# A change to a kernel

A Trainium2 kernel in raw Bass. Each change is traced through the code before it is run; then its result is given, and at the end why.

## The inputs

From the reference program:

~~~python
kernel_name = 'mk_lm_tower_d1_tok_ids1024_r4_ac8eb6'
~~~

The reference program's inputs, by name, type and shape:

~~~text
x: int32 [2, 2048]
L0_tok_emb: float32 [8000, 256]
L0_tok_wq: float32 [256, 256]
L0_tok_bq: float32 [256]
L0_tok_wk: float32 [256, 256]
L0_tok_bk: float32 [256]
L0_tok_wv: float32 [256, 256]
L0_tok_bv: float32 [256]
L0_tok_wo: float32 [256, 256]
L0_tok_bo: float32 [256]
L0_attn_f_in_w: float32 [1024, 256]
L0_attn_f_conv_w: float32 [512, 4]
L0_attn_f_conv_b: float32 [512]
L0_attn_f_xproj_w: float32 [48, 512]
L0_attn_f_dt_w: float32 [512, 16]
L0_attn_f_dt_b: float32 [512]
L0_attn_f_A_log: float32 [512, 16]
L0_attn_f_D: float32 [512]
L0_attn_f_out_w: float32 [256, 512]
L0_attn_b_in_w: float32 [1024, 256]
L0_attn_b_conv_w: float32 [512, 4]
L0_attn_b_conv_b: float32 [512]
L0_attn_b_xproj_w: float32 [48, 512]
L0_attn_b_dt_w: float32 [512, 16]
L0_attn_b_dt_b: float32 [512]
L0_attn_b_A_log: float32 [512, 16]
L0_attn_b_D: float32 [512]
L0_attn_b_out_w: float32 [256, 512]
L0_ffn_U1: float32 [256, 64]
L0_ffn_V1: float32 [64, 1024]
L0_ffn_b1: float32 [1024]
L0_ffn_U2: float32 [1024, 64]
L0_ffn_V2: float32 [64, 256]
L0_ffn_b2: float32 [256]
~~~

## The kernel

This version passes the check below. Parts that the changes do not touch are left out, as marked.

~~~python
import concourse.bass as bass
from concourse import mybir
from contextlib import ExitStack, contextmanager
import numpy as np
FP32 = mybir.dt.float32
BF16 = mybir.dt.bfloat16
I32 = mybir.dt.int32
U32 = mybir.dt.uint32
ALU = mybir.AluOpType
ACT = mybir.ActivationFunctionType
AX = mybir.AxisListType
P = 128
B, S, D = 2, 2048, 256
T = B * S
VOCAB = 8000
H, DK = 16, 16
HG = 4
G = B * H // HG
PARTS = 3
Q_PART = [0, 0, 1, 1, 0, 2, 1]
K_PART = [0, 1, 0, 1, 2, 0, 2]
KQ = DK * len(Q_PART)
KQM = KQ + PARTS
CH = 512
NC = S // CH
NT = S // P
KD = D // P
VW = 32
LN_EPS = 1e-5
DI, DS, DC, R = 512, 16, 4, 16
ND = DI // P
TC = 1024
X_B, X_C, X_DT = 0, 32, 64
X_BC = (X_B, X_C)
XPW = X_DT + R
FF, RK = 1024, 64
TWO_BF16_ONES = float(np.array([0x3F803F80], np.uint32).view(np.float32)[0])
ONE = 1
@contextmanager
def semaphores(nc):
    taken = []
    def sem(name, start=ONE):
        taken.append(nc.alloc_semaphore(name=name))
        if start:
            nc.sync.sem_inc(taken[-1], start)
        return taken[-1]
    yield sem
    nc.clear_and_free_semaphores(taken)
    nc.all_engine_barrier()
def identity(pool, tile, cleared, done):
    pool.memset(tile, 0.0).then_inc(cleared, 1)
    pool.wait_ge(cleared, ONE + 1)
    pool.affine_select(out=tile, in_=tile, compare_op=ALU.not_equal, fill=1.0, base=0,
                       pattern=[[-1, tile.shape[1]]], channel_multiplier=1).then_inc(done, 1)
def embed_and_project(nc, sem, x, emb, weights, biases, q_scr, k_scr, v_all):
    with ExitStack() as ctx:
        def sb(name, shape, dt):
            return ctx.enter_context(nc.sbuf_tensor(name, shape, dt))
        def pb(name, shape, dt):
            return ctx.enter_context(nc.psum_tensor(name, shape, dt))
        ident = sb("p_ident", [P, P], FP32)
# ... lines 62 to 69 left out
        rows = sb("p_rows", [P, 2, 4, D], FP32)
# ... lines 71 to 73 left out
        parts = [sb(f"p_parts{n}", [P, 2, PARTS, KD, CH], BF16) for n in "qk"]
# ... lines 75 to 78 left out
        w_in = sem("w_in")
        cleared, ident_ok = sem("p_cleared"), sem("p_ident_ok")
# ... lines 81 to 90 left out
        stored = [[sem(f"{n}_stored{p}") for p in range(2)] for n in "qk"]
# ... lines 92 to 96 left out
        with nc.Block() as block:
            @block.sync
            def _(sp):
                sp.dma_start(ids_i[:, :], x.rearrange("b (n p) -> (b n) p", p=P)).then_inc(ids_in, 16)
                for w, src in zip(w_sb, weights):
                    sp.dma_start(w[:, :, :], src.rearrange("(k p) n -> p k n", p=P)).then_inc(w_in, 16)
                for bc, src in zip(b_col, biases):
                    sp.dma_start(bc[:, :], src.rearrange("(k p) -> p k", p=P),
                                 allow_slow_non_contiguous=True).then_inc(w_in, 16)
                sp.dma_start(bv_row[:, :], biases[2].partition_broadcast(P)).then_inc(w_in, 16)
                for b, c, n, buf in chunks(sp):
                    for a, scr in enumerate((q_scr, k_scr)):
                        sp.wait_ge(parts_ok[a], ONE + n + 1)
                        for i in range(PARTS):
                            dst = scr[i, bass.ds(b, 1), :, bass.ds(c * CH, CH)].rearrange("b (k p) s -> p (b k) s", p=P)
                            sp.dma_start(dst, parts[a][:, buf, i]).then_inc(stored[a][buf], 16)
                for a in range(2):
                    for buf in range(2):
                        sp.wait_ge(stored[a][buf], ONE + 16 * PARTS * B * NC // 2)
            @block.gpsimd
            def _(pool):
                identity(nc.gpsimd, ident[:, :], cleared, ident_ok)
                for b, c, n, buf in chunks(pool):
                    pool.wait_ge(rows_free, ONE + n + 1)
                    pool.wait_ge(ids_ok, ONE + 1)
                    nc.gpsimd.tensor_copy(ids_c[:, buf], ids_t[:, bass.ds(n * 4, 4)]).then_inc(ids_copied, 1)
                    pool.wait_ge(ids_copied, ONE + n + 1)
                    pool.nop(nofuse=True)
                    for t in range(4):
                        nc.gpsimd.indirect_dma_start(
                            rows[:, buf, t], None, emb,
                            bass.IndirectOffsetOnAxis(ids_c[:, buf, t:t + 1], 0)).then_inc(rows_in[buf], 16)
            @block.tensor
            def _(pe):
# ... lines 131 to 162 left out
            def _(act):
                act.wait_ge(w_in, ONE + 96)
                for b, c, n, buf in chunks(act):
                    act.wait_ge(ht_ps, ONE + n + 1)
                    nc.scalar.activation(hT[:, buf], ps_t[:, :, :], ACT.Copy).then_inc(ht_ok, 1)
                    for a in range(2):
                        act.wait_ge(mm_done[a], ONE + n + 1)
                        act.wait_ge(parts_ok[a], ONE + n)
                        for m in range(KD):
                            nc.scalar.activation(full[a][:, m], ps_qk[a][:, m], ACT.Identity,
                                                 bias=b_col[a][:, m:m + 1]).then_inc(full_ok[a], 1)
            @block.vector
            def _(dve):
# ... lines 176 to 185 left out
                dve.wait_ge(w_in, ONE + 96)
                for b, c, n, buf in chunks(dve):
                    for a in range(2):
                        dve.wait_ge(full_ok[a], ONE + KD * n + KD)
                        dve.wait_ge(stored[a][buf], ONE + (n - buf) * 8 * PARTS)
                        part = [parts[a][:, buf, i] for i in range(PARTS)]
                        done = (n * 2 + a) * 3
                        nc.vector.tensor_copy(part[0], full[a][:, :, :]).then_inc(step, 1)
                        dve.wait_ge(step, ONE + done + 1)
                        nc.vector.tensor_tensor(rest[:, :, :], full[a][:, :, :], part[0], ALU.subtract).then_inc(step, 1)
                        dve.wait_ge(step, ONE + done + 2)
                        nc.vector.tensor_copy(part[1], rest[:, :, :]).then_inc(step, 1)
                        dve.wait_ge(step, ONE + done + 3)
                        nc.vector.tensor_tensor(part[2], rest[:, :, :], part[1], ALU.subtract).then_inc(parts_ok[a], 1)
                        dve.wait_ge(parts_ok[a], ONE + n + 1)
                    dve.wait_ge(v_mm, ONE + n + 1)
                    for g in range(H // HG):
                        cols = slice(g * HG * DK, (g + 1) * HG * DK)
                        last = nc.vector.tensor_tensor(
                            v_all[:, bass.ds(b, 1), g, bass.ds(c * 4, 4)].rearrange("p b t d -> p (b t) d"),
# ... lines 206 to 212 stand in the diff
        def pb(name, shape, dt):
            return ctx.enter_context(nc.psum_tensor(name, shape, dt))
        k_st = sb("a_k", [P, 2, HG, S], BF16)
        q_st = sb("a_q", [P, 2, NC, HG, CH], BF16)
        v_st = sb("a_v", [P, 2, NT, HG, VW], FP32)
        probs = sb("a_probs", [P, 2, HG, CH], FP32)
        o_sb = sb("a_o", [P, 2, CH], FP32)
        ident = sb("a_ident", [P, P], BF16)
        NM = HG * NC
        mx = sb("a_mx", [P, NM, NC], FP32)
        neg = sb("a_neg", [P, NM], FP32)
        neg_rest = sb("a_neg_rest", [P, NM], FP32)
        neg_parts = sb("a_neg_parts", [P, PARTS, NM], BF16)
        neg_rows = sb("a_neg_rows", [PARTS * NM, P], BF16)
# ... lines 227 to 233 stand in the diff
        v_staged = sem("v_staged")
        scored = sem("scored")
        exped = sem("exped")
# ... lines 237 to 244 left out
        BLK = NM * NC
# ... lines 246 to 253 left out
        def groups(eng, body):
            with eng.Fori(0, (G - 2) // 2) as i:
                for buf in range(2):
                    body(i * 2 + buf, buf, False)
            body(G - 2, 0, False)
            body(G - 1, 1, True)
# ... lines 260 to 270 stand in the diff
                                    sp.dma_start(dst[:, h], rows).then_inc(loaded[buf][h], 16)
                                else:
                                    sp.dma_start(dst[:, :, h], rows.rearrange("d (c s) -> d c s", s=CH)
                                                 ).then_inc(loaded[buf][h], 16)
                def store_neg(m, buf, c):
                    sp.wait_ge(neg_t, ONE + m + 1)
                    for i in range(PARTS):
                        dst = q_st[KQ + i:KQ + i + 1, buf, bass.ds(c, 1)].rearrange("a c h (s n) -> a (c h s) n", n=P)
# ... lines 279 to 286 stand in the diff
                def body(g, buf, last):
                    with sp.Fori(1, NC) as c:
                        store_neg(g * NC + c, buf, c)
                    if not last:
                        store_neg(g * NC + NC, 1 - buf, 0)
                        if not (isinstance(g, int) and g == G - 2):
                            sp.wait_ge(scored, ONE + (g + 1) * NC * NT * 2)
                            load(g + 2, buf)
                groups(sp, body)
            @block.gpsimd
            def _(pool):
                nc.gpsimd.memset(v_st[:, :, :, :, :], 0.0).then_inc(consts, 1)
                pool.wait_ge(consts, ONE + 1)
                nc.gpsimd.memset(v_st[:, :, :, :, DK:DK + 1], 1.0).then_inc(consts, 1)
# ... lines 301 to 306 stand in the diff
                        v_st[:, buf, :, :, 0:DK],
                        v_all.rearrange("p b g t (h d) -> p (b g) t h d", d=DK)[:, bass.ds(g, 1)]
# ... lines 309 to 334 left out
            def _(pe):
                def max_blocks(m, buf, c, first, end, loads=None):
                    for i in range(first, end):
                        h, st, tc = i // 16, i // 4 % 4, i % 4
                        if i % 16 == 0 and loads is not None:
                            pe.wait_ge(loaded[buf][h], ONE + loads)
                        before = item(i) - 3
                        if before == NEG:
                            pe.wait_ge(neg_t, ONE + m)
                        elif before > NEG:
                            pe.wait_ge(m_maxed, ONE + m * BLK + before + 2)
                        elif before >= 0:
                            pe.wait_ge(m_maxed, ONE + m * BLK + before + 3)
                        else:
                            pe.wait_ge(m_maxed, ONE + m * BLK + (1, 2, 0)[i])
                        nc.tensor.matmul(bank(i), q_st[0:KQ, buf, bass.ds(c, 1), h, st * P:(st + 1) * P].rearrange("p c n -> p (c n)"),
                                         k_st[0:KQ, buf, h, tc * CH:(tc + 1) * CH],
                                         start=True, stop=True).then_inc(m_scored, 1)
# ... lines 353 to 363 left out
                def chunk(g, buf, c, first, m_buf, m_c, with_neg):
# ... lines 365 to 373 left out
                    for t in range(NT):
                        maximum()
                        for half in range(2):
                            pe.wait_ge(exped, ONE + e * NT * 2 + t * 2 + half + 1)
# ... lines 378 to 385 left out
                        if with_neg and t == 3:
                            if m_buf is None:
                                transpose_neg(e + 1, G * NC * BLK + 2)
                            else:
                                transpose_neg(e + 1, (e + AHEAD) * BLK + NEG)
                        maximum()
                        if t > 0 or not first:
                            pe.wait_ge(exped, ONE + e * NT * 2 + t * 2 + 2)
                            if t == 1:
                                pe.wait_ge(o_copied, ONE + e)
# ... lines 396 to 405 stand in the diff
                    chunk(g, buf, 0, True, buf, AHEAD, True)
                    with pe.Fori(1, NC - AHEAD) as c:
# ... lines 408 to 419 left out
            def _(act):
                def copy_neg(m):
                    act.wait_ge(neg_ps, ONE + m + 1)
                    act.wait_ge(neg_in, ONE + 16 * PARTS * m)
                    nc.scalar.activation(neg_rows[:, :], ps_n, ACT.Copy).then_inc(neg_t, 1)
                def copy_out(g, c, e):
                    act.wait_ge(pv_done, ONE + NT * e)
                    act.wait_ge(o_stored, ONE + 16 * HG * (e - 1))
                    nc.scalar.activation(o_sb[:, 0], ps_o[:, :], ACT.Copy).then_inc(o_copied, 1)
# ... lines 429 to 432 left out
                def chunk(g, c, first, with_neg):
                    e = g * NC + c
                    for t in range(NT):
# ... lines 436 to 439 left out
                        for half in range(2):
                            act.wait_ge(scored, ONE + e * NT * 2 + t * 2 + half + 1)
                            nc.scalar.activation(probs[:, t % 2, 2 * half:2 * half + 2], ps_s[half][:, :, :], ACT.Exp,
                                                 scale=float(DK) ** -0.5).then_inc(exped, 1)
# ... lines 444 to 449 stand in the diff
                    with act.Fori(1, NC - 1 if last else NC) as c:
                        chunk(g, c, False, True)
                    if last:
                        chunk(g, NC - 1, False, False)
# ... lines 454 to 459 stand in the diff
                    for i in range(BLK):
                        dve.wait_ge(m_scored, ONE + m * BLK + i + 1)
                        if i == 0:
                            dve.wait_ge(neg_ok, ONE + m)
                        nc.vector.reduce_max(mx[:, i // NC, i % NC:i % NC + 1], bank(i), AX.X).then_inc(m_maxed, 1)
                    dve.wait_ge(m_maxed, ONE + m * BLK + BLK + 2)
                    dve.wait_ge(neg_split, ONE + m)
                    nc.vector.reduce_max(neg[:, :], mx[:, :, :], AX.X, negate=True).then_inc(neg_ok, 1)
                for buf in range(2):
                    nc.vector.memset(k_st[96:128, buf].rearrange("p h s -> p (h s)").bitcast(FP32),
                                     TWO_BF16_ONES).then_inc(ones_ok, 1)
# ... lines 471 to 543 stand in the diff
        last = nc.vector.bn_stats(stats[:, t], h[:, t])
    last.then_inc(step, 1)
    dve.wait_ge(step, ONE + 2 * n + 1)
    dve.nop(nofuse=True)
    for t in range(4):
        last = nc.vector.bn_aggr(mv[:, t], stats[:, t])
# ... lines 550 to 554 left out
        last = nc.vector.tensor_scalar(xn[:, t], h[:, t], mv[:, t, 0:1], rstd[:, t:t + 1], ALU.subtract, ALU.mult)
# ... lines 556 to 565 left out
        for buf in (1, 0):
# ... lines 567 to 572 left out
def attention_out(nc, sem, o_scr, inv_scr, wo, bo, h_scr, xn_scr):
    with ExitStack() as ctx:
        def sb(name, shape, dt):
            return ctx.enter_context(nc.sbuf_tensor(name, shape, dt))
        def pb(name, shape, dt):
            return ctx.enter_context(nc.psum_tensor(name, shape, dt))
        ident = sb("o_ident", [P, P], FP32)
# ... lines 580 to 594 left out
        w_in, cleared, ident_ok = sem("o_w_in"), sem("o_cleared"), sem("o_ident_ok")
# ... lines 596 to 602 left out
        with nc.Block() as block:
            @block.sync
            def _(sp):
                rows = B * H
# ... lines 607 to 615 left out
                heads = P // DK
                for b, c, n, buf in batch_chunks(sp):
                    sp.wait_ge(on_ok, ONE + n - buf)
                    for m in range(KD):
                        src = o_scr.rearrange("(b g) h r s -> b (g h) r s", b=B)[bass.ds(b, 1), m * heads:(m + 1) * heads, :,
                                                                               bass.ds(c * CH, CH)]
                        src = src.rearrange("b h r s -> (b h) r s")
                        sp.dma_start(o_in[:, buf, m], src[:, 0:DK]).then_inc(in_ok[buf], 16)
                        scale = inv_scr.rearrange("(b h) s -> b h s", b=B)[bass.ds(b, 1), m * heads:(m + 1) * heads,
# ... lines 625 to 628 left out
            def _(pool):
                identity(nc.gpsimd, ident[:, :], cleared, ident_ok)
                nc.gpsimd.memset(eps[:, :], LN_EPS).then_inc(eps_ok, 1)
            @block.tensor
            def _(pe):
# ... lines 634 to 653 left out
            def _(act):
                act.wait_ge(eps_ok, ONE + 1)
                for b, c, n, buf in batch_chunks(act):
                    act.wait_ge(mv_ok, ONE + n + 1)
                    nc.scalar.activation(std[:, :], mv[:, :, 1], ACT.Sqrt, bias=eps[:, :]).then_inc(std_ok, 1)
                    act.wait_ge(t_ps, ONE + n + 1)
                    act.wait_ge(x_stored[buf], ONE + (n - buf) * 8)
                    nc.scalar.activation(xt[:, buf], ps_t[:, buf], ACT.Copy).then_inc(t_ok, 1)
                    act.dma_start(h_scr[bass.ds(n * 4, 4)].rearrange("t p d -> p t d"), h[:, buf]).then_inc(h_stored[buf], 16)
                    act.wait_ge(t_ok, ONE + n + 1)
                    act.dma_start(xn_scr[bass.ds(b, 1), :, bass.ds(c * CH, CH)].rearrange("b (k p) s -> p (b k) s", p=P),
                                  xt[:, buf]).then_inc(x_stored[buf], 16)
                for buf in range(2):
                    act.wait_ge(h_stored[buf], ONE + 16 * B * NC // 2)
                    act.wait_ge(x_stored[buf], ONE + 16 * B * NC // 2)
            @block.vector
            def _(dve):
                def scale(n, buf):
                    dve.wait_ge(in_ok[buf], ONE + (n - buf) * 32 + 64)
                    dve.wait_ge(h_ps, ONE + n - buf)
                    nc.vector.tensor_tensor(o_n[:, buf], o_in[:, buf], inv[:, buf], ALU.mult).then_inc(on_ok, 1)
                def norm(n, buf):
                    dve.wait_ge(h_ps, ONE + n + 1)
                    dve.wait_ge(h_stored[buf], ONE + (n - buf) * 8)
                    nc.vector.tensor_tensor(h[:, buf], ps_h[:, buf], bias[:, None, :].to_broadcast([P, 4, D]),
                                            ALU.add).then_inc(h_ok, 1)
                    dve.wait_ge(h_ok, ONE + n + 1)
                    dve.wait_ge(t_ps, ONE + n - buf)
                    normalize(nc, dve, h[:, buf], stats, mv, std[:, :], rstd[:, :], xn[:, buf], (step, mv_ok, std_ok, xn_ok), n)
                dve.wait_ge(sums_in, ONE + 16 * NC)
                nc.vector.reciprocal(sums[:, :], sums[:, :]).then_inc(inv_ok, 1)
                dve.wait_ge(w_in, ONE + 32)
                in_steps(dve, scale, norm)
def mamba(nc, sem, tag, backward, w, win_scr, xp_scr, dtw_scr, xn_scr, y_scr):
    with ExitStack() as ctx:
        def sb(name, shape, dt):
            return ctx.enter_context(nc.sbuf_tensor(tag + name, shape, dt))
        def pb(name, shape, dt):
            return ctx.enter_context(nc.psum_tensor(tag + name, shape, dt))
        def sem_(name):
            return sem(tag + name)
        win = sb("win", [P, KD, 2 * DI], FP32)
        xc = sb("xc", [P, ND, S], FP32)
        zs = sb("zs", [P, ND, S], FP32)
        delta = sb("delta", [P, ND, S], FP32)
        du = sb("du", [P, ND, S], FP32)
        bc_parts = sb("bc_parts", [PARTS * DS, 2, S], BF16)
        sel = sb("sel", [PARTS * DS, DS, P], BF16)
        ident = sb("ident", [P, P], FP32)
        wxp = sb("wxp", [P, ND, XPW], FP32)
# ... lines 704 to 710 stand in the diff
        PAD = DC - 1
        XH = S + PAD + 1
        words = KD * S + 2 * XH + 2 * CH + 2 * PARTS * CH // 2 + CH
        stage = sb("stage", [P, max(words, 12 * TC)], FP32)
        at = 0
        def carve(shape):
            nonlocal at
            size = 1
            for s in shape:
# ... lines 720 to 725 left out
            return view.rearrange(f"p ({' '.join(names)}) -> p {' '.join(names)}", **dict(zip(names, shape)))
# ... lines 727 to 732 left out
        bc = carve([4, TC]).rearrange("p (n i) s -> p n i s", i=2)
        da = carve([4, TC])
        hs = carve([4, TC])
        ps_y = pb("ps_y", [P, 2, TC], FP32)
# ... lines 737 to 743 stand in the diff
        pad_ok, conv_step, conv_ok, xc_ok = sem_("pad_ok"), sem_("conv_step"), sem_("conv_ok"), sem_("xc_ok")
        xp_ps, dt_ok, part1, rest_ok = sem_("xp_ps"), sem_("dt_ok"), sem_("part1"), sem_("rest_ok")
        part2, part3 = sem_("part2"), sem_("part3")
        bc_in = [sem_("bc_in0"), sem_("bc_in1")]
        dl_ps, dl_abs, dl_relu = sem_("dl_ps"), sem_("dl_abs"), sem_("dl_relu")
        dl_exp, dl_log, dl_sum, du_ok = sem_("dl_exp"), sem_("dl_log"), sem_("dl_sum"), sem_("du_ok")
        bc_ps = [sem_("b_ps"), sem_("c_ps")]
        bc_ok = [sem_("b_ok"), sem_("c_ok")]
        acur_ok, da_ok, h_ok = sem_("acur_ok"), sem_("da_ok"), sem_("h_ok")
        u_ok = sem_("u_ok")
        g_ok = sem_("g_ok")
        summed = sem_("summed")
        y_ok = sem_("y_ok")
        carry_ok, diag_ok, stored = sem_("carry_ok"), sem_("diag_ok"), sem_("stored")
        NCP = ND // 2
        NTC = S // TC
# ... lines 760 to 763 left out
        UPS = 2 * ND * NC
        def when(tc):
            return (NTC - 1) - tc if backward else tc
        def pairs(eng, body):
            def of_batch(b):
                with eng.Fori(0, NCP) as dp:
                    body(b * NCP + dp, dp)
            return of_batch
        def span(tile, dp, i, tc):
            return tile[:, bass.ds(dp * 2 + i, 1), when(tc) * TC:(when(tc) + 1) * TC].rearrange("p a s -> p (a s)")
# ... lines 774 to 785 stand in the diff
                    for p, c in enumerate(ORDER):
                        sp.wait_ge(part3, ONE + b * NC + p + 1)
                        for i in range(PARTS):
                            for j in range(2):
# ... lines 790 to 799 stand in the diff
                pool.wait_ge(ident_ok, ONE + 1)
                nc.gpsimd.memset(sel[:, :, :], 0.0).then_inc(sel_step, 1)
                for i in range(PARTS):
                    pool.wait_ge(sel_step, ONE + i + 1)
                    nc.gpsimd.affine_select(out=sel[:, :, :], in_=sel[:, :, :], compare_op=ALU.not_equal, fill=1.0,
                                            base=-i * DS, pattern=[[-1, DS], [0, P]], channel_multiplier=1
                                            ).then_inc(sel_step, 1)
                pool.wait_ge(sel_step, ONE + PARTS + 1)
                pool.sem_inc(g_ok, 4)
                pool.sem_inc(sel_ok, 1)
                def body(pair, dp):
                    for k in range(TILES):
                        m = k // 2
                        pool.wait_ge(bc_ok[1], ONE + pair * STEPS + m + 1)
                        pool.wait_ge(h_ok, ONE + pair * TILES + k + 1)
                        nc.gpsimd.tensor_tensor(da[:, k % 4], hs[:, k % 4], bc[:, m % 2, 1], ALU.mult).then_inc(g_ok, 1)
                stage_b = pairs(pool, body)
                with pool.Fori(0, B) as b:
                    for p, c in enumerate(ORDER[:-1]):
                        pool.wait_ge(dl_sum, ONE + b * NC + p + 1)
                        pool.wait_ge(xc_ok, ONE + ND * (b + 1))
# ... lines 821 to 824 left out
            def _(pe):
# ... lines 826 to 873 left out
                def project(b, p):
# ... lines 875 to 879 left out
                    for k in range(ND):
                        last = nc.tensor.matmul(ps_bc[0][0:XPW, p % 2 * CH:(p % 2 + 1) * CH], wxp[:, k],
                                                xc[:, k, c * CH:(c + 1) * CH], start=k == 0, stop=k == ND - 1)
                    last.then_inc(xp_ps, 1)
                def deltas(b, p):
                    pe.wait_ge(dt_ok, ONE + b * NC + p + 1)
                    for dt in range(ND):
                        if p:
                            pe.wait_ge(dl_relu, ONE + (b * NC + p - 1) * ND + dt + 1)
                        nc.tensor.matmul(ps_y[:, dt // NH, (dt % NH) * CH:(dt % NH + 1) * CH], wdt[:, dt * P:(dt + 1) * P],
                                         dt_in[0:R, p % 2], start=True, stop=True).then_inc(dl_ps, 1)
                pe.wait_ge(win_in, ONE + 16)
                pe.sem_inc(summed, 4)
# ... lines 893 to 898 stand in the diff
                    project(b, 0)
                    project(b, 1)
# ... lines 901 to 906 left out
                    pe.wait_ge(dl_relu, ONE + (b + 1) * NC * ND)
                    pe.wait_ge(ident_ok, ONE + 1)
                    pe.wait_ge(sel_ok, ONE + 1)
                    for buf in range(2):
                        pe.wait_ge(bc_in[buf], ONE + (b + 1) * 16 * PARTS * 2 * NC // 2)
                    pe.nop(nofuse=True)
# ... lines 913 to 923 stand in the diff
                        return
                    act.wait_ge(bc_ps[j], ONE + pair * STEPS + m + 1)
                    act.wait_ge(used, ONE + pair * TILES + 2 * m + 2)
                    nc.scalar.activation(bc[:, m % 2, j], ps_bc[j][:, :], ACT.Copy).then_inc(bc_ok[j], 1)
# ... lines 928 to 934 stand in the diff
                        m, i = divmod(k, 2)
                        act.wait_ge(summed, ONE + pair * TILES + k + 1)
                        act.nop(nofuse=True)
                        nc.scalar.activation(da[:, k % 4], span(delta, dp, i, m // DS), ACT.Exp,
                                             scale=a_cur[:, i, m % DS:m % DS + 1]).then_inc(da_ok, 1)
                        if i == 0:
                            copy(pair, m, 1, g_ok)
                            copy(pair, m + 1, 0, u_ok)
# ... lines 943 to 945 left out
                def take_x(b, dt):
                    for c in range(NC):
                        act.wait_ge(up_ps, ONE + b * UPS + dt * NC + c + 1)
                        if dt >= 2 and c == 0:
                            act.wait_ge(conv_ok, ONE + b * ND + dt - 1)
                        off = (0 if backward else PAD) + c * CH
                        nc.scalar.activation(xh[:, dt % 2, off:off + CH], bank(c), ACT.Copy).then_inc(up_ok, 1)
                def take_z(b, dt):
                    for c in range(NC):
                        act.wait_ge(up_ps, ONE + b * UPS + (ND + dt) * NC + c + 1)
                        nc.scalar.activation(zs[:, dt, c * CH:(c + 1) * CH], bank(c), ACT.Silu).then_inc(up_ok, 1)
                def silu_x(b, dt):
                    act.wait_ge(conv_ok, ONE + b * ND + dt + 1)
                    nc.scalar.activation(xc[:, dt], xc[:, dt], ACT.Silu).then_inc(xc_ok, 1)
                def delta_logs(b, p):
                    cols_c = slice(ORDER[p] * CH, (ORDER[p] + 1) * CH)
                    for dt in range(ND):
                        act.wait_ge(dl_ps, ONE + (b * NC + p) * ND + dt + 1)
                        nc.scalar.activation(delta[:, dt, cols_c], bank(dt), ACT.Abs, bias=cols[:, 1, dt:dt + 1]
                                             ).then_inc(dl_abs, 1)
                    act.wait_ge(dl_abs, ONE + (b * NC + p + 1) * ND)
                    nc.scalar.activation(delta[:, :, cols_c], delta[:, :, cols_c], ACT.Exp, scale=-1.0).then_inc(dl_exp, 1)
                    act.wait_ge(dl_exp, ONE + b * NC + p + 1)
                    nc.scalar.activation(delta[:, :, cols_c], delta[:, :, cols_c], ACT.Ln, bias=1.0).then_inc(dl_log, 1)
                with act.Fori(0, B) as b:
                    act.wait_ge(g_ok, ONE + b * NCP * TILES + 4)
                    for c in range(NC):
                        act.dma_start(xn[:, :, c * CH:(c + 1) * CH],
                                      xn_scr[bass.ds(b, 1), :, c * CH:(c + 1) * CH].rearrange("b (k p) s -> p (b k) s", p=P)
                                      ).then_inc(xn_in[c], 16)
                    take_x(b, 0)
                    take_x(b, 1)
                    take_x(b, 2)
# ... lines 979 to 985 stand in the diff
                    silu_x(b, 3)
                    take_z(b, 2)
                    take_z(b, 3)
                    for p in range(NC):
                        act.wait_ge(xp_ps, ONE + b * NC + p + 1)
                        if p >= 2:
                            act.wait_ge(dl_ps, ONE + (b * NC + p - 1) * ND)
                            act.wait_ge(bc_in[p % 2], ONE + b * 16 * PARTS * NC + 16 * PARTS * 2)
                        bank_p = slice(p % 2 * CH, (p % 2 + 1) * CH)
                        nc.scalar.activation(dt_in[0:R, p % 2], ps_bc[0][X_DT:X_DT + R, bank_p], ACT.Copy).then_inc(dt_ok, 1)
                        nc.scalar.activation(split[0:X_DT - 16, p % 2, 0], ps_bc[0][0:X_DT - 16, bank_p], ACT.Copy).then_inc(part1, 1)
# ... lines 997 to 999 left out
                        nc.scalar.activation(split[0:X_DT - 16, p % 2, 1], rest[0:X_DT - 16, :], ACT.Copy).then_inc(part2, 1)
# ... lines 1001 to 1004 left out
            def _(dve):
                dve.wait_ge(w_in, ONE + 7 * 16)
# ... lines 1007 to 1066 left out
                with dve.Fori(0, B) as b:
# ... lines 1068 to 1070 left out
                    for dt in range(ND):
                        dve.wait_ge(up_ok, ONE + b * UPS + (dt + 1) * NC + 4)
                        for tap in range(DC):
                            lo = PAD - tap if backward else tap
                            src = xh[:, dt % 2, lo:lo + S]
# ... lines 1076 to 1102 left out
def mamba_out_and_ffn(nc, sem, y_scr, ow_scr, h_scr, u1, v1, b1, u2, v2, b2, out):
# ... lines 1104 to 1106 left out
    with ExitStack() as ctx:
        def sb(name, shape, dt):
            return ctx.enter_context(nc.sbuf_tensor("ffn_" + name, shape, dt))
        def pb(name, shape, dt):
            return ctx.enter_context(nc.psum_tensor("ffn_" + name, shape, dt))
        ident = sb("ident", [P, P], FP32)
# ... lines 1113 to 1137 left out
        w_in, cleared, ident_ok, eps_ok = s_("w_in"), s_("cleared"), s_("ident_ok"), s_("eps_ok")
# ... lines 1139 to 1145 left out
        stored = [s_("stored0"), s_("stored1")]
# ... lines 1147 to 1152 left out
        with nc.Block() as block:
            @block.sync
            def _(sp):
                for z in range(2):
                    sp.dma_start(wo[:, z * ND:(z + 1) * ND], ow_scr[z]).then_inc(wo_in, 16)
                for b, c, n, buf in batch_chunks(sp):
                    sp.wait_ge(h_ps, ONE + n - buf)
                    sp.wait_ge(hb_ok, ONE + n - buf)
                    for z in range(2):
                        sp.dma_start(y[:, buf, z * ND:(z + 1) * ND],
                                     y_scr[z, bass.ds(b, 1), :, bass.ds(c * CH, CH)].rearrange("b (k p) s -> p (b k) s", p=P)
                                     ).then_inc(y_in[buf], 16)
                    sp.dma_start(h[:, buf], h_scr[bass.ds(n * 4, 4)].rearrange("t p d -> p t d")).then_inc(y_in[buf], 16)
            @block.gpsimd
            def _(pool):
                identity(nc.gpsimd, ident[:, :], cleared, ident_ok)
                nc.gpsimd.memset(eps[:, :], LN_EPS).then_inc(eps_ok, 1)
            @block.tensor
            def _(pe):
# ... lines 1172 to 1221 left out
            def _(act):
# ... lines 1223 to 1259 left out
            def _(dve):
# ... lines 1261 to 1277 left out
                dve.wait_ge(w_in, ONE + 6 * 16)
                norm(0, 0)
                chunks(dve, body)
def lm_tower(nc, a, out):
    def scratch(name, shape, dt):
        return nc.dram_tensor(name, shape, dt, kind="Internal").ap()
    q_scr = scratch("q_scr", [PARTS, B, D, S], BF16)
    k_scr = scratch("k_scr", [PARTS, B, D, S], BF16)
    o_scr = scratch("o_scr", [G, HG, DK + 1, S], FP32)
    inv_scr = scratch("inv_scr", [B * H, S], FP32)
    h_scr = scratch("h_scr", [T // P, P, D], FP32)
    xn_scr = scratch("xn_scr", [B, D, S], FP32)
    y_scr = scratch("y_scr", [2, B, DI, S], FP32)
    win_scr = scratch("win_scr", [2, D, 2 * DI], FP32)
    xp_scr = scratch("xp_scr", [2, P, ND, XPW], FP32)
    dtw_scr = scratch("dtw_scr", [2, R, DI], FP32)
# ... lines 1294 to 1307 stand in the diff
        with semaphores(nc) as sem:
            mamba(nc, sem, "fb"[z] + "_", z == 1, dirs[z], win_scr[z], xp_scr[z], dtw_scr[z], xn_scr, y_scr[z])
    with semaphores(nc) as sem:
        mamba_out_and_ffn(nc, sem, y_scr, ow_scr, h_scr, a["L0_ffn_U1"], a["L0_ffn_V1"], a["L0_ffn_b1"],
# ... lines 1312 to 1326 left out
~~~

## The check

Each version is built for the chip and then run in the instruction-level simulator with its race detector on. The run must end, and the outputs must be finite and agree with the reference within bounds. A version can fail by a data race, a semaphore race, a deadlock, NaN or inf, wrong values, a read of memory that it has not written, or a refusal by the build. The simulator fills memory that was never written with NaN and refuses most reads of bytes that still belong to an earlier tile.

## Change 1, to the kernel above

~~~diff
--- before.py
+++ after.py
@@ -206,7 +206,63 @@
                             ps_v[:, :, cols],
                             bv_row[:, None, cols].to_broadcast([P, 4, HG * DK]), ALU.add)
                     last.then_inc(v_ok, 1)
-def attention(nc, sem, q_scr, k_scr, v_all, o_scr):
+def weight_transposes(nc, sem, sb, ident, banks, dirs, win_scr, xp_scr, dtw_scr, ow_scr):
+    win = sb("w_in", [P, 2, 2 * DI // P, D], FP32)
+    xp = sb("w_xp", [R + 2 * DS, 2, DI], FP32)
+    dtw = sb("w_dt", [P, 2, ND, R], FP32)
+    ow = sb("w_out", [P, 2, KD, DI], FP32)
+    win_t = sb("w_in_t", [P, 2, KD, 2 * DI], FP32)
+    xp_t = sb("w_xp_t", [P, 2, ND, XPW], FP32)
+    dtw_t = sb("w_dt_t", [R, 2, DI], FP32)
+    ow_t = sb("w_out_t", [P, 2, ND, D], FP32)
+    loaded, pads_ok = sem("w_loaded"), sem("w_pads_ok")
+    transposed, copied, stored = sem("w_transposed"), sem("w_copied"), sem("w_stored")
+    blocks = []
+    for z in range(2):
+        for m in range(2 * DI // P):
+            for k in range(KD):
+                blocks.append((win[:, z, m, k * P:(k + 1) * P], P, P,
+                               [(win_t[:, z, k, m * P:(m + 1) * P], 0, P)]))
+        for k in range(ND):
+            cols = slice(k * P, (k + 1) * P)
+            blocks.append((xp[:, z, cols], R + 2 * DS, P,
+                           [(xp_t[:, z, k, X_DT:X_DT + R], 0, R), (xp_t[:, z, k, X_B:X_B + DS], R, R + DS),
+                            (xp_t[:, z, k, X_C:X_C + DS], R + DS, R + 2 * DS)]))
+            blocks.append((dtw[:, z, k], P, R, [(dtw_t[:, z, cols], 0, P)]))
+            for m in range(KD):
+                blocks.append((ow[:, z, m, cols], P, P, [(ow_t[:, z, k, m * P:(m + 1) * P], 0, P)]))
+    def load(eng):
+        for z, w in enumerate(dirs):
+            eng.dma_start(win[:, z], w["in_w"].rearrange("(m p) k -> p m k", p=P)).then_inc(loaded, 16)
+            eng.dma_start(xp[:, z], w["xproj_w"]).then_inc(loaded, 16)
+            eng.dma_start(dtw[:, z], w["dt_w"].rearrange("(k p) r -> p k r", p=P)).then_inc(loaded, 16)
+            eng.dma_start(ow[:, z], w["out_w"].rearrange("(m p) k -> p m k", p=P)).then_inc(loaded, 16)
+    def clear():
+        nc.gpsimd.memset(xp_t[:, :, :, :], 0.0).then_inc(pads_ok, 1)
+    def transpose(pe, i):
+        src, rows, cols, _ = blocks[i]
+        if i == 0:
+            pe.wait_ge(loaded, ONE + 8 * 16)
+        if i >= len(banks):
+            pe.wait_ge(copied, ONE + i - len(banks) + 1)
+        nc.tensor.transpose(banks[i % len(banks)][0:cols, 0:rows], src, ident[0:rows, 0:rows]).then_inc(transposed, 1)
+    def copy(act, i):
+        _, rows, cols, dsts = blocks[i]
+        if i == 0:
+            act.wait_ge(pads_ok, ONE + 1)
+        act.wait_ge(transposed, ONE + i + 1)
+        for dst, a, b in dsts:
+            last = nc.scalar.activation(dst, banks[i % len(banks)][0:cols, a:b], ACT.Copy)
+        last.then_inc(copied, 1)
+    def store(eng):
+        eng.wait_ge(copied, ONE + len(blocks))
+        for z in range(2):
+            eng.dma_start(win_scr[z].rearrange("(k p) m -> p k m", p=P), win_t[:, z]).then_inc(stored, 16)
+            eng.dma_start(xp_scr[z], xp_t[:, z]).then_inc(stored, 16)
+            eng.dma_start(dtw_scr[z], dtw_t[:, z]).then_inc(stored, 16)
+            eng.dma_start(ow_scr[z], ow_t[:, z]).then_inc(stored, 16)
+    return load, clear, transpose, copy, store, len(blocks), copied, stored
+def attention(nc, sem, q_scr, k_scr, v_all, o_scr, weights):
     with ExitStack() as ctx:
         def sb(name, shape, dt):
             return ctx.enter_context(nc.sbuf_tensor(name, shape, dt))
@@ -227,7 +283,11 @@
         ps_s = [pb(f"a_ps_s{i}", [P, 2, CH], FP32) for i in range(2)]
         ps_m = pb("a_ps_m", [P, 3, CH], FP32)
         ps_o = pb("a_ps_o", [P, CH], FP32)
+        ident32 = sb("a_ident32", [P, P], FP32)
+        w_load, w_clear, w_transpose, w_copy, w_store, w_count, w_copied, w_stored = weight_transposes(
+            nc, sem, sb, ident32, [ps_s[i // 2][:, i % 2] for i in range(4)], *weights)
         a_cleared, a_ident_ok = sem("a_cleared"), sem("a_ident_ok")
+        ident32_ok = sem("a_ident32_ok")
         consts = sem("a_consts")
         ones_ok = sem("ones_ok")
         loaded = [[sem(f"loaded{p}{h}") for h in range(HG)] for p in range(2)]
@@ -260,11 +320,12 @@
         with nc.Block() as block:
             @block.sync
             def _(sp):
-                def load(g, buf):
-                    for h in range(HG):
+                def load(g, buf, heads=range(HG), parts=range(len(Q_PART))):
+                    for h in heads:
                         for stack, scr, part in ((k_st, k_scr, K_PART), (q_st, q_scr, Q_PART)):
                             src = scr.rearrange("a b (g h d) s -> a (b g) h d s", h=HG, d=DK)
-                            for i, a in enumerate(part):
+                            for i in parts:
+                                a = part[i]
                                 rows = src[a, bass.ds(g, 1), h].rearrange("g d s -> (g d) s")
                                 dst = stack[i * DK:(i + 1) * DK, buf]
                                 if stack is k_st:
@@ -279,8 +340,11 @@
                         sp.dma_start(dst, neg_rows[i * NM:(i + 1) * NM, :]).then_inc(neg_in, 16)
                     sp.wait_ge(neg_in, ONE + 16 * PARTS * (m + 1))
                     sp.nop(nofuse=True)
+                first_parts, last_part = range(len(Q_PART) - 1), [len(Q_PART) - 1]
+                load(0, 0, [0], first_parts)
                 sp.wait_ge(ones_ok, ONE + 1)
-                load(0, 0)
+                load(0, 0, [0], last_part)
+                load(0, 0, range(1, HG))
                 store_neg(0, 0, 0)
                 sp.wait_ge(ones_ok, ONE + 2)
                 load(1, 1)
@@ -301,6 +365,8 @@
                 pool.wait_ge(consts, ONE + 2)
                 identity(nc.gpsimd, ident[:, :], a_cleared, a_ident_ok)
                 pool.wait_ge(a_ident_ok, ONE + 1)
+                nc.gpsimd.tensor_copy(ident32[:, :], ident[:, :]).then_inc(ident32_ok, 1)
+                w_clear()
                 def stage_v(g, buf):
                     pool.nop(nofuse=True)
                     nc.gpsimd.tensor_copy(
@@ -396,10 +462,18 @@
                             values(buf, (t - 1) % NT)
                 pe.wait_ge(a_ident_ok, ONE + 1)
                 pe.wait_ge(consts, ONE + 2)
-                max_blocks(0, 0, 0, 0, BLK, 16 * 2 * len(Q_PART))
+                PER_BLOCK = 2
+                W_BLOCKS = w_count // PER_BLOCK
+                max_blocks(0, 0, 0, 0, BLK - W_BLOCKS, 16 * 2 * len(Q_PART))
+                pe.wait_ge(ident32_ok, ONE + 1)
+                for i in range(W_BLOCKS):
+                    for j in range(PER_BLOCK):
+                        w_transpose(pe, PER_BLOCK * i + j)
+                    max_blocks(0, 0, 0, BLK - W_BLOCKS + i, BLK - W_BLOCKS + i + 1, 16 * 2 * len(Q_PART))
                 max_blocks(1, 0, 1, 0, NEG)
                 transpose_neg(0, BLK + NEG)
                 max_blocks(1, 0, 1, NEG, BLK)
+                pe.wait_ge(w_copied, ONE + w_count)
                 def body(g, buf, last):
                     pe.wait_ge(v_staged, ONE + g + 1)
                     pe.nop(nofuse=True)
@@ -444,6 +518,10 @@
                         if t == 0 and not first:
                             copy_out(g, c - 1, e)
                 act.sem_inc(exped, 2)
+                w_load(act)
+                for i in range(w_count):
+                    w_copy(act, i)
+                w_store(act)
                 copy_neg(0)
                 def body(g, buf, last):
                     chunk(g, 0, True, True)
@@ -454,6 +532,7 @@
                     copy_out(g, NC - 1, g * NC + NC)
                 groups(act, body)
                 act.wait_ge(o_stored, ONE + 16 * HG * G * NC)
+                act.wait_ge(w_stored, ONE + 8 * 16)
             @block.vector
             def _(dve):
                 def maxima(m):
@@ -471,73 +550,6 @@
                 dve.sem_inc(m_maxed, 2)
                 with dve.Fori(0, G * NC) as m:
                     maxima(m)
-def transpose_weights(nc, sem, dirs, win_scr, xp_scr, dtw_scr, ow_scr):
-    with ExitStack() as ctx:
-        def sb(name, shape, dt):
-            return ctx.enter_context(nc.sbuf_tensor(name, shape, dt))
-        ident = sb("w_ident", [P, P], FP32)
-        win = sb("w_in", [P, 2, 2 * DI // P, D], FP32)
-        xp = sb("w_xp", [R + 2 * DS, 2, DI], FP32)
-        dtw = sb("w_dt", [P, 2, ND, R], FP32)
-        ow = sb("w_out", [P, 2, KD, DI], FP32)
-        win_t = sb("w_in_t", [P, 2, KD, 2 * DI], FP32)
-        xp_t = sb("w_xp_t", [P, 2, ND, XPW], FP32)
-        dtw_t = sb("w_dt_t", [R, 2, DI], FP32)
-        ow_t = sb("w_out_t", [P, 2, ND, D], FP32)
-        NB = 4
-        ps = [ctx.enter_context(nc.psum_tensor(f"w_ps{i}", [P, CH], FP32)) for i in range(NB)]
-        loaded, cleared, ident_ok = sem("w_loaded"), sem("w_cleared"), sem("w_ident_ok")
-        pads_ok = sem("w_pads_ok")
-        transposed, copied, stored = sem("w_transposed"), sem("w_copied"), sem("w_stored")
-        blocks = []
-        for z in range(2):
-            for m in range(2 * DI // P):
-                for k in range(KD):
-                    blocks.append((win[:, z, m, k * P:(k + 1) * P], P, P,
-                                   [(win_t[:, z, k, m * P:(m + 1) * P], 0, P)]))
-            for k in range(ND):
-                cols = slice(k * P, (k + 1) * P)
-                blocks.append((xp[:, z, cols], R + 2 * DS, P,
-                               [(xp_t[:, z, k, X_DT:X_DT + R], 0, R), (xp_t[:, z, k, X_B:X_B + DS], R, R + DS),
-                                (xp_t[:, z, k, X_C:X_C + DS], R + DS, R + 2 * DS)]))
-                blocks.append((dtw[:, z, k], P, R, [(dtw_t[:, z, cols], 0, P)]))
-                for m in range(KD):
-                    blocks.append((ow[:, z, m, cols], P, P, [(ow_t[:, z, k, m * P:(m + 1) * P], 0, P)]))
-        with nc.Block() as block:
-            @block.sync
-            def _(sp):
-                for z, w in enumerate(dirs):
-                    sp.dma_start(win[:, z], w["in_w"].rearrange("(m p) k -> p m k", p=P)).then_inc(loaded, 16)
-                    sp.dma_start(xp[:, z], w["xproj_w"]).then_inc(loaded, 16)
-                    sp.dma_start(dtw[:, z], w["dt_w"].rearrange("(k p) r -> p k r", p=P)).then_inc(loaded, 16)
-                    sp.dma_start(ow[:, z], w["out_w"].rearrange("(m p) k -> p m k", p=P)).then_inc(loaded, 16)
-                sp.wait_ge(copied, ONE + len(blocks))
-                for z in range(2):
-                    sp.dma_start(win_scr[z].rearrange("(k p) m -> p k m", p=P), win_t[:, z]).then_inc(stored, 16)
-                    sp.dma_start(xp_scr[z], xp_t[:, z]).then_inc(stored, 16)
-                    sp.dma_start(dtw_scr[z], dtw_t[:, z]).then_inc(stored, 16)
-                    sp.dma_start(ow_scr[z], ow_t[:, z]).then_inc(stored, 16)
-                sp.wait_ge(stored, ONE + 8 * 16)
-            @block.gpsimd
-            def _(pool):
-                identity(nc.gpsimd, ident[:, :], cleared, ident_ok)
-            @block.tensor
-            def _(pe):
-                pe.wait_ge(ident_ok, ONE + 1)
-                pe.wait_ge(loaded, ONE + 8 * 16)
-                for i, (src, rows, cols, _) in enumerate(blocks):
-                    if i >= NB:
-                        pe.wait_ge(copied, ONE + i - NB + 1)
-                    nc.tensor.transpose(ps[i % NB][0:cols, 0:rows], src, ident[0:rows, 0:rows]).then_inc(transposed, 1)
-            @block.vector
-            def _(dve):
-                nc.vector.memset(xp_t[:, :, :, :], 0.0).then_inc(pads_ok, 1)
-                dve.wait_ge(pads_ok, ONE + 1)
-                for i, (_, rows, cols, dsts) in enumerate(blocks):
-                    dve.wait_ge(transposed, ONE + i + 1)
-                    for dst, a, b in dsts:
-                        last = nc.vector.tensor_copy(dst, ps[i % NB][0:cols, a:b])
-                    last.then_inc(copied, 1)
 def normalize(nc, dve, h, stats, mv, std, rstd, xn, sems, n):
     step, mv_ok, std_ok, xn_ok = sems
     for t in range(4):
@@ -704,7 +716,7 @@
         wdt = sb("wdt", [R, DI], FP32)
         conv_w = sb("conv_w", [P, ND, DC], FP32)
         cols = sb("cols", [P, 3, ND], FP32)
-        a_neg = sb("a_neg", [P, ND, DS], FP32)
+        a_log = sb("a_log", [P, ND, DS], FP32)
         a_cur = sb("a_cur", [P, 2, DS], FP32)
         diag = sb("diag", [P, 2, P], FP32)
         carry = sb("carry", [P, DS, 2], FP32)
@@ -737,7 +749,7 @@
         ps_bc = [pb(f"ps_bc{i}", [P, TC], FP32) for i in range(2)]
         NH = TC // CH
         w_in, cleared, ident_ok = sem_("w_in"), sem_("cleared"), sem_("ident_ok")
-        sel_step, sel_ok, a_step, a_ok = sem_("sel_step"), sem_("sel_ok"), sem_("a_step"), sem_("a_ok")
+        sel_step, sel_ok, a_step = sem_("sel_step"), sem_("sel_ok"), sem_("a_step")
         win_in = sem_("win_in")
         xn_in = [sem_(f"xn_in{c}") for c in range(NC)]
         up_ps, up_ok = sem_("up_ps"), sem_("up_ok")
@@ -774,12 +786,14 @@
         with nc.Block() as block:
             @block.sync
             def _(sp):
-                sp.dma_start(win[:, :, :], win_scr.rearrange("(k p) m -> p k m", p=P)).then_inc(win_in, 16)
+                for half in range(2):
+                    sp.dma_start(win[:, :, half * DI:(half + 1) * DI],
+                                 win_scr[:, half * DI:(half + 1) * DI].rearrange("(k p) m -> p k m", p=P)).then_inc(win_in, 16)
                 sp.dma_start(conv_w[:, :, :], w["conv_w"].rearrange("(k p) c -> p k c", p=P)).then_inc(w_in, 16)
                 for i, name in enumerate(("conv_b", "dt_b", "D")):
                     sp.dma_start(cols[:, i], w[name].rearrange("(k p) -> p k", p=P),
                                  allow_slow_non_contiguous=True).then_inc(w_in, 16)
-                sp.dma_start(a_neg[:, :, :], w["A_log"].rearrange("(k p) n -> p k n", p=P)).then_inc(w_in, 16)
+                sp.dma_start(a_log[:, :, :], w["A_log"].rearrange("(k p) n -> p k n", p=P)).then_inc(w_in, 16)
                 sp.dma_start(wxp[:, :, :], xp_scr).then_inc(w_in, 16)
                 sp.dma_start(wdt[:, :], dtw_scr).then_inc(w_in, 16)
                 with sp.Fori(0, B) as b:
@@ -790,10 +804,13 @@
                                 sp.dma_start(bc_parts[i * DS:(i + 1) * DS, j, c * CH:(c + 1) * CH],
                                              split[X_BC[j]:X_BC[j] + DS, p % 2, i]).then_inc(bc_in[p % 2], 16)
                     with sp.Fori(0, NCP) as dp:
-                        sp.wait_ge(y_ok, ONE + (b * NCP + dp + 1) * NTC * 2 + 1)
-                        sp.dma_start(y_scr[bass.ds(b, 1), bass.ds(dp * 2 * P, 2 * P)].rearrange("b (k p) s -> p (b k) s", p=P),
-                                     zs[:, bass.ds(dp * 2, 2), :]).then_inc(stored, 16)
-                sp.wait_ge(stored, ONE + 16 * B * NCP)
+                        for tc in range(NTC):
+                            sp.wait_ge(y_ok, ONE + (b * NCP + dp) * NTC * 2 + 2 * tc + 3)
+                            steps = slice(when(tc) * TC, (when(tc) + 1) * TC)
+                            sp.dma_start(y_scr[bass.ds(b, 1), bass.ds(dp * 2 * P, 2 * P), steps]
+                                         .rearrange("b (k p) s -> p (b k) s", p=P),
+                                         zs[:, bass.ds(dp * 2, 2), steps]).then_inc(stored, 16)
+                sp.wait_ge(stored, ONE + 16 * B * NCP * NTC)
             @block.gpsimd
             def _(pool):
                 identity(nc.gpsimd, ident[:, :], cleared, ident_ok)
@@ -893,6 +910,8 @@
                 with pe.Fori(0, B) as b:
                     pe.wait_ge(y_ok, ONE + b * NCP * NTC * 2 + 1)
                     for m in range(2 * ND):
+                        if m == ND:
+                            pe.wait_ge(win_in, ONE + 32)
                         up(b, m)
                     pe.wait_ge(w_in, ONE + 7 * 16)
                     pe.wait_ge(xc_ok, ONE + ND * (b + 1))
@@ -913,11 +932,6 @@
                     stage_b(b)
             @block.scalar
             def _(act):
-                act.wait_ge(w_in, ONE + 7 * 16)
-                nc.scalar.activation(a_neg[:, :, :], a_neg[:, :, :], ACT.Exp).then_inc(a_step, 1)
-                act.wait_ge(a_step, ONE + 1)
-                nc.scalar.activation(a_neg[:, :, :], a_neg[:, :, :], ACT.Copy, scale=-1.0).then_inc(a_ok, 1)
-                act.wait_ge(a_ok, ONE + 1)
                 act.sem_inc(up_ok, 4)
                 def copy(pair, m, j, used):
                     if m >= STEPS:
@@ -928,7 +942,9 @@
                 def body(pair, dp):
                     act.wait_ge(da_ok, ONE + pair * TILES)
                     act.nop(nofuse=True)
-                    nc.scalar.activation(a_cur[:, :, :], a_neg[:, bass.ds(dp * 2, 2), :], ACT.Copy).then_inc(acur_ok, 1)
+                    nc.scalar.activation(a_cur[:, :, :], a_log[:, bass.ds(dp * 2, 2), :], ACT.Exp).then_inc(a_step, 1)
+                    act.wait_ge(a_step, ONE + pair + 1)
+                    nc.scalar.activation(a_cur[:, :, :], a_cur[:, :, :], ACT.Copy, scale=-1.0).then_inc(acur_ok, 1)
                     copy(pair, 0, 0, u_ok)
                     act.wait_ge(acur_ok, ONE + pair + 1)
                     for k in range(TILES):
@@ -979,7 +995,7 @@
                     silu_x(b, 0)
                     take_x(b, 3)
                     silu_x(b, 1)
-                    act.wait_ge(stored, ONE + 16 * NCP * b)
+                    act.wait_ge(stored, ONE + 16 * NCP * NTC * b)
                     take_z(b, 0)
                     silu_x(b, 2)
                     take_z(b, 1)
@@ -1294,14 +1310,12 @@
     ow_scr = scratch("ow_scr", [2, P, ND, D], FP32)
     names = ("in_w", "conv_w", "conv_b", "xproj_w", "dt_w", "dt_b", "A_log", "D", "out_w")
     dirs = [{n: a[f"L0_attn_{z}_{n}"] for n in names} for z in "fb"]
-    with semaphores(nc) as sem:
-        transpose_weights(nc, sem, dirs, win_scr, xp_scr, dtw_scr, ow_scr)
     with nc.sbuf_tensor("v_all", [P, B, H // HG, NT, HG * DK], FP32) as v_all:
         with semaphores(nc) as sem:
             embed_and_project(nc, sem, a["x"], a["L0_tok_emb"], [a[f"L0_tok_w{n}"] for n in "qkv"],
                               [a[f"L0_tok_b{n}"] for n in "qkv"], q_scr, k_scr, v_all)
         with semaphores(nc) as sem:
-            attention(nc, sem, q_scr, k_scr, v_all, o_scr)
+            attention(nc, sem, q_scr, k_scr, v_all, o_scr, (dirs, win_scr, xp_scr, dtw_scr, ow_scr))
     with semaphores(nc) as sem:
         attention_out(nc, sem, o_scr, inv_scr, a["L0_tok_wo"], a["L0_tok_bo"], h_scr, xn_scr)
     for z in range(2):
~~~

### Trace

1. The diff, in order:
   - `weight_transposes` replaces the separate phase. It adds SBUF `w_*` tiles, semaphores `w_loaded`, `w_pads_ok`, `w_transposed`, `w_copied`, `w_stored`, and five helpers.
   - `attention` gains `weights`, `ident32`, `ident32_ok`, and four banks taken from `ps_s`.
   - SP `load` takes `heads` and `parts`; part of load(0, 0) moves ahead of `ones_ok`.
   - Pool copies `ident` to `ident32` and clears `xp_t`.
   - PE splits `max_blocks(0, …)` and interleaves transposes, then waits `w_copied`.
   - ACT loads, copies and stores the weights, and waits `w_stored` at the end.
   - `transpose_weights` and its call are removed.
   - mamba: `a_neg` becomes `a_log`, `a_ok` goes, and ACT's `w_in` wait and initial exp go. `a_cur` gets Exp and then a negating Copy.
   - mamba: the `win` load becomes two DMAs on `win_in`, with a PE wait of `ONE + 32` at `m == ND`. The y store is split by `tc`, and the `stored` counts grow.

2. Space in attention, per partition.
   - Old: k_st, q_st and v_all 32768 each, v_st and probs 16384 each, o_sb 4096, small tiles about 992. Total 136160.
   - New: ident32 512, win 16384, xp 4096, dtw 512, ow 8192, win_t 16384, xp_t 2560, dtw_t 4096, ow_t 8192. Total 60928.
   - Sum 197088, against about 208 KiB. It fits.
   - PSUM: `ps_s` 4 banks, `ps_m` 3, `ps_o` 1, so 8 and none new.

3. Block counts. Per z: 8·2 = 16 `win` blocks, plus 4·(1+1+2) = 16, gives 32. Both directions give 64. `W_BLOCKS` = 32, and `BLK` = 16·4 = 64, so the first call covers 0..31 and the loop covers 32..63. The `loaded` tests at i = 32 and 48 still happen, because `i % 16 == 0` is tested inside each one-block call. No block is lost.

4. Can a transpose overwrite a bank before ACT has read it? Transpose 4 waits `copied >= ONE + 1`, which is copy 0 of the same bank. Transpose 63 waits ONE + 60, which is copy 59, and 63 % 4 = 59 % 4. The copy of block i waits `transposed >= ONE + i + 1`. For xp blocks the last of three copies carries the increment, on ACT, whose queue is strict FIFO. After the last block, `pe.wait_ge(w_copied, ONE + w_count)` precedes the first score matmul into `ps_s`. Closed. The definitions of `bank` and `item` are left out; the waits with distance 3 fit the three banks of `ps_m`.

5. Operands. `xp[:, z, cols]` is [48, 128], and its transpose fills [128, 48] with `ident[0:48, 0:48]`. Slices 0:16, 16:32 and 32:48 go to columns 64, 0 and 32 of `xp_t`. `dtw` [128, 16] becomes [16, 128]. All are FP32, and ACT may read PSUM and write SBUF. `ident32` is written by Pool from SBUF after `a_ident_ok`, and PE waits `ident32_ok`. The memset of `xp_t` is met by `pads_ok` at copy 0.

6. Is there a cycle in the new prologue? PE needs `loaded` from ACT's DMAs, which wait for nothing. ACT's copies need Pool's memset, which waits on Pool's own steps only. ACT reaches `copy_neg(0)` after copy 63, and PE issues transpose 63 before `transpose_neg(0, …)`. The maxima that PE interleaves need DVE only. No cycle. Final wait `w_stored >= ONE + 128` matches eight DMAs.

7. SP load split. `first_parts` = 0..5 touches rows 0..95. The ones memset covers `k_st[96:128]`, and part 6 (rows 96..111) still waits `ones_ok >= ONE + 1`. `loaded[0][0]` gets 6·2 + 2 = 14 increments of 16, equal to `16 * 2 * len(Q_PART)`. Closed.

8. mamba ACT lost its `w_in` wait. Who orders `a_log` before the Exp? DVE starts with `dve.wait_ge(w_in, ONE + 7 * 16)`, which is all seven DMAs. ACT's `silu_x(b, 0)` waits `conv_ok`, which the convolution on DVE raises. The printed order of ACT's loop puts `silu_x` ahead of `delta_logs` definitions' use; the call of the pair body is left out, but it needs the deltas. `cols` is covered by the same path.

9. `a_cur`. `act.wait_ge(da_ok, ONE + pair * TILES)` and the nop end the earlier readers. Exp raises `a_step` once per pair, the wait is `ONE + pair + 1`, then the in-place Copy raises `acur_ok`, which is awaited. The pair counts 0, 1, 2, 3 agree. The Copy of -exp gives the former value.

10. The `win` load. SP now issues:
   `sp.dma_start(win[:, :, half * DI:(half + 1) * DI], …).then_inc(win_in, 16)`
   for half 0 and half 1 with no wait between them, both on `win_in`. The unchanged PE line is `pe.wait_ge(win_in, ONE + 16)`, followed in the loop by `up(b, m)` for m = 0..3, and only then `pe.wait_ge(win_in, ONE + 32)`. The intent is that 17 means half 0 has landed. Is that so?

11. Test by values. `win_in` starts at 1. Both DMAs are in flight, each adding 16 as its engines finish. The value 17 can come from half 0 alone, from half 1 alone, or from a mixture such as 10 of half 0 and 6 of half 1. The Trainium skill's DMA page says that data descriptors are not completed FIFO per issuing engine, and that with two DMAs in flight on one semaphore a wait for the first multiple of 16 can pass before the first DMA has landed. It asks for one semaphore per in-flight slot. Being on the SP queue together therefore closes nothing.

12. Does another wait on `win_in` stand before `up(b, 0)`? PE also waits `y_ok` (an initial count) and, inside `up`, lines left out; `xn_in` concerns only `xn`. Of the waits printed before m = 0, none is on `win_in` other than 17. The wait of 33 comes at m = 4, after the matmuls for m = 0..3 have read columns 0..511. Before the change one DMA made 17 exact. Elsewhere in the kernel, staged loads use a semaphore per piece (`xn_in[c]`, `loaded[buf][h]`), or wait for the sum of all DMAs issued. So the wait at 17 can be met by different increments.

13. y store. With NTC = 2 the wait is base + 2·tc + 3: +3 for tc 0, and +5 for tc 1, which equals the old `(… + 1) * NTC * 2 + 1`. The extra one is the prologue count. `stored` totals 16·2·2·2 = 128, and ACT's `16 * NCP * NTC * b` is 64 at b = 1, all of batch 0, whose stores are all issued before batch 1's. The DVE lines that raise `y_ok` are left out.

14. Weighing. The attention merge, the `a_cur` rewrite and the split store close on their counts. The fault of steps 10 to 12 is present on every schedule as a structure: two unordered DMAs feed one semaphore and a wait stands at the midpoint. The semaphore itself is the thing met first. The forecast is that the race detector reports a semaphore race on `win_in` in the first mamba call.

Verdict before the run: it fails with a semaphore race (chance of passing: 8 in 100).

### Result

The version failed with a semaphore race.

~~~text
SemaphoreRace: PE (I-10798) waits for semaphore $106 f_win_in >= 17, which can be met by SP (I-10193) (incremented it to 1), SP (I-10236) (incremented it to 17) and also by SP (I-10193) (incremented it to 1), SP (I-10237) (incremented it to 33): on hardware the wait may pass after either.
~~~

## Trying a fix

Steps 10 to 12 found it: PE I-10798 waits for `f_win_in` >= 17, SP I-10236 and I-10237 are the two half loads, and I-10193 is the starting 1. Each half needs its own semaphore, as `xn_in[c]` has; the staging stays.

~~~diff
--- before.py
+++ after.py
@@ -751,5 +751,5 @@
         w_in, cleared, ident_ok = sem_("w_in"), sem_("cleared"), sem_("ident_ok")
         sel_step, sel_ok, a_step = sem_("sel_step"), sem_("sel_ok"), sem_("a_step")
-        win_in = sem_("win_in")
+        win_in, win_in_z = sem_("win_in"), sem_("win_in_z")
         xn_in = [sem_(f"xn_in{c}") for c in range(NC)]
         up_ps, up_ok = sem_("up_ps"), sem_("up_ok")
@@ -789,5 +789,5 @@
                 for half in range(2):
                     sp.dma_start(win[:, :, half * DI:(half + 1) * DI],
-                                 win_scr[:, half * DI:(half + 1) * DI].rearrange("(k p) m -> p k m", p=P)).then_inc(win_in, 16)
+                                 win_scr[:, half * DI:(half + 1) * DI].rearrange("(k p) m -> p k m", p=P)).then_inc((win_in, win_in_z)[half], 16)
                 sp.dma_start(conv_w[:, :, :], w["conv_w"].rearrange("(k p) c -> p k c", p=P)).then_inc(w_in, 16)
                 for i, name in enumerate(("conv_b", "dt_b", "D")):
@@ -912,5 +912,5 @@
                     for m in range(2 * ND):
                         if m == ND:
-                            pe.wait_ge(win_in, ONE + 32)
+                            pe.wait_ge(win_in_z, ONE + 16)
                         up(b, m)
                     pe.wait_ge(w_in, ONE + 7 * 16)
~~~

`win_in` now receives only half 0, so 17 means that it has landed; `win_in_z` at 17 covers half 1 before `m == ND`. The added semaphore replaces the removed `a_ok` in number, and no tile grows. The other new multi-DMA waits take full totals. The remaining risk is a hidden fault in the split y store or in `a_log`, whose ordering rests partly on left-out lines. Chance of passing: 85 in 100.

The patched version passed the check.

The run confirms that the race on `f_win_in` is gone and that no second fault shows in the check; the patched version was not run on a chip. The patch cures the fault and keeps the two staged halves. The try's "Each half needs its own semaphore" is too strict: SP could also have waited for half 0 on `win_in` before it issued half 1. The forecast's "take full totals" is false of `stored` at b = 1: that wait counts batch 0's 64 of 128. It is safe if batch 1's stores come after the wait, which rests likely on left-out DVE lines that raise `y_ok`.

## Why change 1 failed

The deciding rule comes from the Trainium skill's DMA page: with two DMAs in flight on one semaphore, a wait for the first multiple of 16 can pass before the first has landed. Before the change one DMA fed `win_in`, so 17 meant all of `win`.

The skill page records stale reads on trn2 from this pattern. That harm was not run for this kernel.

The trace in hindsight. The forecast was right, and by the right cause; steps 10 to 12 decided it.

Step 6 is false in "The maxima that PE interleaves need DVE only": at i = 32 and 48 the interleaved `max_blocks` calls also wait on `loaded[0][2]` and `loaded[0][3]`, which SP's loads raise. Those loads wait at most on `ones_ok` from DVE and stand before `store_neg(0, 0, 0)`, so the conclusion that there is no cycle stands.

Steps 4, 8, 12 and 13 leaned on left-out lines (`item`, `bank`, the ACT pair call, `up`, the `y_ok` increments); the patched version leaves those places unchanged. The trace named no second fault, and the run of the patched version showed none.

To carry over. When one DMA is split into pieces that are awaited separately, check that each piece has its own semaphore, or that every increment which a wait does not count is ordered after that wait or after the increments that it counts.
